# Three-layer compressed feature-interaction network with a top MLP, batch 1024

A Trainium2 kernel in raw Bass, and a series of changes to it. Each change is traced through the code, then its result is given.

The kernel handles 1024 rows in eight groups of 128, each cut into four blocks of 32 rows and 20 steps per block. GpSimd gathers 39 embedding rows per sample, the scalar and tensor engines turn them into `x0`, and sync copies shifted rows of `x0` into `x0_shifted`, so that `product` on the vector engine forms layer 0's pairwise products. `high` and `low` split each product into two parts for three matmuls into `ps_x1`; layer 1 runs through five PSUM banks, whose contents the scalar and vector engines scale into `terms` and GpSimd sums. Pair sums then feed layer 2 and a three-layer MLP, one group later. Each engine runs its own program, and counting semaphores alone order the engines and the reuse of buffers such as `prods`, `ps_misc` and `e_rows`.

## The inputs

The reference program's inputs, by name, type and shape:

~~~text
dense_ctx: float32 [1024, 16]
ids: int32 [1024, 39]
tbl_0: float32 [125000, 16]
tbl_1: float32 [125000, 16]
tbl_2: float32 [125000, 16]
tbl_3: float32 [1000, 16]
tbl_4: float32 [125000, 16]
tbl_5: float32 [1250, 16]
tbl_6: float32 [12500, 16]
tbl_7: float32 [12500, 16]
tbl_8: float32 [1000, 16]
tbl_9: float32 [125000, 16]
tbl_10: float32 [1250, 16]
tbl_11: float32 [1000, 16]
tbl_12: float32 [1000, 16]
tbl_13: float32 [1250, 16]
tbl_14: float32 [1250, 16]
tbl_15: float32 [1250, 16]
tbl_16: float32 [125000, 16]
tbl_17: float32 [12500, 16]
tbl_18: float32 [12500, 16]
tbl_19: float32 [125000, 16]
tbl_20: float32 [1250, 16]
tbl_21: float32 [12500, 16]
tbl_22: float32 [1250, 16]
tbl_23: float32 [1250, 16]
tbl_24: float32 [1250, 16]
tbl_25: float32 [1250, 16]
tbl_26: float32 [125000, 16]
tbl_27: float32 [12500, 16]
tbl_28: float32 [125000, 16]
tbl_29: float32 [1250, 16]
tbl_30: float32 [12500, 16]
tbl_31: float32 [125000, 16]
tbl_32: float32 [1250, 16]
tbl_33: float32 [1000, 16]
tbl_34: float32 [125000, 16]
tbl_35: float32 [125000, 16]
tbl_36: float32 [1250, 16]
tbl_37: float32 [1000, 16]
tbl_38: float32 [125000, 16]
W_top1: float32 [400, 512]
b_top1: float32 [512]
W_top2: float32 [512, 256]
b_top2: float32 [256]
W_top3: float32 [256, 1]
L0_rec_W0: float32 [128, 1521]
L0_rec_b0: float32 [128]
L0_rec_W1: float32 [128, 4992]
L0_rec_b1: float32 [128]
L0_rec_W2: float32 [128, 4992]
L0_rec_b2: float32 [128]
~~~

## The kernel

This version passes the check below.

~~~python
from contextlib import ExitStack
import numpy as np
import concourse.bass as bass
from concourse import mybir
F32 = mybir.dt.float32
F32R = mybir.dt.float32r
I32 = mybir.dt.int32
U32 = mybir.dt.uint32
ALU = mybir.AluOpType
ACT = mybir.ActivationFunctionType
AX = mybir.AxisListType
P = 128
NF = 39
D = 16
H = 128
B = 1024
GROUP = 128
GROUPS = B // GROUP
BLOCK = 32
BLOCKS = GROUP // BLOCK
COLS = BLOCK * D
TILE = P // D
TILES = BLOCK // TILE
PAIRS = TILES // 2
CHUNKS = 10
STEPS = PAIRS * CHUNKS
SHIFTS = NF // 2 + 1
ROWS0 = 3 * NF
CHUNKS0 = -(-SHIFTS // 3)
NP2 = NF + 1
FIELDS = [range(4 * c, min(4 * c + 4, NF)) for c in range(CHUNKS)]
ACT_CHUNKS = (1, 3, 5, 7, 9)
TERMS = sum(len(FIELDS[c]) for c in ACT_CHUNKS)
DVE_UPTO, ACT_UPTO = [0], [0]
for c, f in enumerate(FIELDS):
    DVE_UPTO.append(DVE_UPTO[-1] + 2 * len(f) * (c not in ACT_CHUNKS))
    ACT_UPTO.append(ACT_UPTO[-1] + 2 * len(f) * (c in ACT_CHUNKS))
PER_PAIR = DVE_UPTO[-1]
PRODUCT_AT = {0: 0, 2: 1, 4: 2, 6: 3, 8: 4, 10: 5, 12: 6}
HIGH_AT = {1: 0, 3: 1, 5: 2, 7: 3, 9: 4, 11: 5, 13: 6}
LOW_AT = {2: 0, 4: 1, 6: 2, 8: 3, 10: 4, 12: 5, 14: 6}
LAYER0_AT = {5: 0, 7: 1, 9: 2, 11: 3, 13: 4, 15: 5, 16: 6}
TOP1_AT = [2, 4, 6, 13]
PARTS = 5
EARLY = [range(0, 5), range(5, 10)]
REST = [range(i, min(i + 6, NF)) for i in range(10, NF, 6)]
def shifts0(c):
    return range(3 * c, min(3 * c + 3, SHIFTS))
def bank(c, q):
    return (2 * c + q) % PARTS
def rows0(c):
    return NF * len(shifts0(c))
def build(nc, t):
    ctx = ExitStack()
    with ctx:
        def sb(name, shape, dt=F32):
            return ctx.enter_context(nc.sbuf_tensor(name, shape, dt))
        def ps(name, shape):
            return ctx.enter_context(nc.psum_tensor(name, shape, F32))
        def sem(name):
            return ctx.enter_context(nc.semaphore(name))
        w1_hi = sb("w1_hi", [P, NF, H], F32R)
        w1_lo = sb("w1_lo", [P, NF, H], F32R)
        w2 = sb("w2", [P, NF, H])
        w0_hi = sb("w0_hi", [ROWS0, CHUNKS0, H], F32R)
        w0_lo = sb("w0_lo", [ROWS0, CHUNKS0, H], F32R)
        ident = sb("ident", [P, P])
        own_row = sb("own_row", [P, TILE])
        bias0 = sb("bias0", [P, 1])
        bias1 = sb("bias1", [P, H])
        bias2 = sb("bias2", [P, 1])
        bias2_sum = sb("bias2_sum", [P, 1])
        wt1 = sb("wt1", [P, 3, 512])
        wt1_dense = sb("wt1_dense", [D, 512])
        wt2 = sb("wt2", [P, 4, 256])
        wt3 = sb("wt3", [P, 2])
        bt1 = sb("bt1", [P, 4])
        bt2 = sb("bt2", [P, 2])
        ids = sb("ids", [P, NF], I32)
        gathered = sb("gathered", [P, NF, D])
        e_rows = sb("e_rows", [P, D, ROWS0])
        x0 = sb("x0", [ROWS0, COLS])
        x0_shifted = sb("x0_shifted", [ROWS0, CHUNKS0, COLS])
        x0_t = [sb(f"x0_t{i}", [P, TILES, NF]) for i in range(2)]
        x0_blocks = [sb(f"x0_blocks{i}", [P, TILES, NP2, TILE]) for i in range(2)]
        prods = [sb(f"prods{i}", [ROWS0, COLS]) for i in range(2)]
        prods_hi = [sb(f"prods_hi{i}", [ROWS0, COLS], F32R) for i in range(2)]
        prods_lo = [sb(f"prods_lo{i}", [ROWS0, COLS], F32R) for i in range(2)]
        x1 = sb("x1", [P, COLS])
        x1_hi = [sb(f"x1_hi{i}", [P, COLS], F32R) for i in range(2)]
        x1_lo = [sb(f"x1_lo{i}", [P, COLS], F32R) for i in range(2)]
        terms = [[sb(f"terms{i}{q}", [P, TERMS + 1, H]) for q in range(2)] for i in range(2)]
        w0_raw, w0_mirror = (x[0:ROWS0, 0:CHUNKS0, :] for x in terms[0])
        pair_sums = sb("pair_sums", [P, NP2, GROUP])
        w1_raw = pair_sums
        z0 = sb("z0", [P, GROUP])
        z_top = sb("z_top", [P, 3, GROUP])
        dense = sb("dense", [D, GROUP])
        h1 = sb("h1", [P, 4, GROUP])
        h2 = sb("h2", [P, 2, GROUP])
        y = sb("y", [1, GROUP])
        parts = [ps(f"part{i}", [P, 512]) for i in range(PARTS)]
        ps_x1 = ps("ps_x1", [P, 512])
        ps_misc = ps("ps_misc", [P, 512])
        ps_top = ps("ps_top", [P, 512])
        s_w1 = sem("w1_loaded")
        s_w0 = sem("w0_loaded")
        s_const = sem("constants_loaded")
        s_top_w = sem("top_weights_loaded")
        s_ids = sem("ids_loaded")
        s_gathered = sem("tables_gathered")
        s_w1hi = sem("w1_hi_ready")
        s_w1lo = sem("w1_lo_ready")
        s_w0sum = sem("w0_folded")
        s_w0hi = sem("w0_hi_ready")
        s_w0lo = sem("w0_lo_ready")
        s_b2 = sem("bias2_sum_ready")
        s_ones = sem("own_row_columns_ready")
        s_erows = sem("e_rows_ready")
        s_turned = sem("x0_turned")
        s_x0 = sem("x0_ready")
        s_turned_t = sem("x0_t_turned")
        s_x0t = sem("x0_t_ready")
        s_blocks = sem("x0_blocks_ready")
        s_shifted = [sem(f"x0_shifted{c}_loaded") for c in range(CHUNKS0)]
        s_prods = sem("products_ready")
        s_high = sem("products_hi_ready")
        s_low = sem("products_lo_ready")
        s_l0 = sem("layer0_matmuls")
        s_x1 = sem("x1_ready")
        s_x1hi = sem("x1_hi_ready")
        s_x1lo = sem("x1_lo_ready")
        s_z0 = sem("z0_ready")
        s_part = sem("part_full")
        s_acc = sem("vector_terms_added")
        s_term = sem("scalar_terms_ready")
        s_tree = sem("gpsimd_sums")
        s_folds = sem("vector_folds")
        s_x2 = sem("x2_ready")
        s_p2 = sem("pair_sums_done")
        s_p2out = sem("pair_sums_stored")
        s_ztop = sem("z_top_copies")
        s_z2 = sem("z2_done")
        s_z2out = sem("z2_stored")
        s_dense = sem("dense_loaded")
        s_h1 = sem("h1_done")
        s_h1out = sem("h1_stored")
        s_h2 = sem("h2_done")
        s_h2out = sem("h2_stored")
        s_y = sem("y_done")
        s_yout = sem("y_copied")
        s_stored = sem("y_written")
        s_met = sem("transposes_begun")
        s_begun = sem("gathers_begun")
        def some(count):
            return not isinstance(count, int) or count > 0
        def tile(q, n):
            return slice((2 * n + q) * P, (2 * n + q + 1) * P)
        block = ctx.enter_context(nc.Block())
        @block.sync
        def _(sp):
            sp.dma_start(ids[:], t["ids"][0:GROUP, :]).then_inc(s_ids, 16)
            sp.dma_start(ident[:], t["ident"]).then_inc(s_const, 16)
            sp.dma_start(own_row[:], t["own_row"]).then_inc(s_const, 16)
            sp.dma_start(bias0[:], t["b0"]).then_inc(s_const, 16)
            sp.dma_start(bias1[:], t["b1"].to_broadcast([P, H])).then_inc(s_const, 16)
            sp.dma_start(bias2[:], t["b2"]).then_inc(s_const, 16)
            sp.dma_start(w1_raw[:, 0:NF, :], t["w1"]).then_inc(s_w1, 16)
            sp.dma_start(w0_raw, t["w0"]).then_inc(s_w0, 16)
            sp.dma_start(w0_mirror, t["w0_mirror"]).then_inc(s_w0, 16)
            sp.dma_start(w2[:], t["w2"]).then_inc(s_top_w, 16)
            sp.dma_start(wt1[:], t["wt1"]).then_inc(s_top_w, 16)
            sp.dma_start(wt1_dense[:], t["wt1_dense"]).then_inc(s_top_w, 16)
            sp.dma_start(wt2[:], t["wt2"]).then_inc(s_top_w, 16)
            sp.dma_start(wt3[:], t["wt3"]).then_inc(s_top_w, 16)
            sp.dma_start(bt1[:], t["bt1"]).then_inc(s_top_w, 16)
            sp.dma_start(bt2[:], t["bt2"]).then_inc(s_top_w, 16)
            def shift(m):
                sp.wait_ge(s_x0, m + 1)
                for c in range(CHUNKS0):
                    for i, s in enumerate(shifts0(c)):
                        sp.dma_start(x0_shifted[i * NF:(i + 1) * NF, c, :],
                                     x0[s:s + NF, :]).then_inc(s_shifted[c], 16)
            def group(g, first, last, before_last):
                n = BLOCKS * g
                shift(n + 2)
                shift(n + 3)
                if not (last or before_last):
                    shift(n + 4)
                    sp.wait_ge(s_gathered, (g + 2) * NF * 16)
                    sp.dma_start(ids[:], t["ids"][bass.ds((g + 2) * GROUP, GROUP), :]).then_inc(s_ids, 16)
                elif before_last:
                    shift(n + 4)
                if not first:
                    sp.wait_ge(s_h1, g)
                sp.dma_start(dense[:], t["dense"][:, bass.ds(g * GROUP, GROUP)]).then_inc(s_dense, 16)
                if not last:
                    shift(n + 5)
                if not first:
                    sp.wait_ge(s_yout, g)
                    sp.dma_start(t["y"][:, bass.ds((g - 1) * GROUP, GROUP)], y[:]).then_inc(s_stored, 16)
            sp.wait_ge(s_gathered, NF * 16)
            sp.dma_start(ids[:], t["ids"][GROUP:2 * GROUP, :]).then_inc(s_ids, 16)
            shift(0)
            shift(1)
            group(0, True, False, False)
            with sp.Fori(1, GROUPS - 2) as g:
                group(g, False, False, False)
            group(GROUPS - 2, False, False, True)
            group(GROUPS - 1, False, True, False)
            sp.wait_ge(s_yout, GROUPS)
            sp.dma_start(t["y"][:, B - GROUP:B], y[:]).then_inc(s_stored, 16)
            sp.wait_ge(s_stored, 16 * GROUPS)
        @block.gpsimd
        def _(pool):
            def gather(fields):
                for f in fields:
                    pool.indirect_dma_start(
                        out=gathered[:, f, :], out_offset=None, in_=t[f"tbl_{f}"],
                        in_offset=bass.IndirectOffsetOnAxis(ap=ids[:, f:f + 1].bitcast(U32), axis=0),
                    ).then_inc(s_gathered, 16)
            def spread(par, m):
                pool.wait_ge(s_x0t, m + 1)
                if some(TILES * (m - 1)):
                    pool.wait_ge(s_p2, TILES * (m - 1))
                for i in range(TILES):
                    ins = pool.tensor_tensor(
                        x0_blocks[par][:, i, 0:NF, :],
                        x0_t[par][:, i, :].unsqueeze(2).to_broadcast([P, NF, TILE]),
                        own_row[:].unsqueeze(1).to_broadcast([P, NF, TILE]), ALU.mult)
                ins.then_inc(s_blocks, 1)
            def sums_early(u, i):
                k = 12 * u
                for q, x in enumerate(terms[i]):
                    pool.wait_ge(s_term, 2 * TERMS * u + ACT_UPTO[4] - 4 * (1 - q))
                    pool.tensor_tensor(x[:, 0:4, :], x[:, 0:4, :], x[:, 4:8, :], ALU.add).then_inc(s_tree, 1)
                for q, x in enumerate(terms[i]):
                    pool.wait_ge(s_tree, k + 1 + q)
                    pool.wait_ge(s_term, 2 * TERMS * u + ACT_UPTO[6] - 4 * (1 - q))
                    pool.tensor_tensor(x[:, 0:4, :], x[:, 0:4, :], x[:, 8:12, :], ALU.add).then_inc(s_tree, 1)
                for q, x in enumerate(terms[i]):
                    pool.wait_ge(s_tree, k + 3 + q)
                    pool.tensor_tensor(x[:, 0:2, :], x[:, 0:2, :], x[:, 2:4, :], ALU.add).then_inc(s_tree, 1)
                for q, x in enumerate(terms[i]):
                    pool.wait_ge(s_tree, k + 5 + q)
                    pool.tensor_tensor(x[:, 0, :], x[:, 0, :], x[:, 1, :], ALU.add).then_inc(s_tree, 1)
            def sums_late(u, i):
                k = 12 * u + 8
                for q, x in enumerate(terms[i]):
                    pool.wait_ge(s_folds, 2 * u + 1 + q)
                    pool.tensor_tensor(x[:, 12:14, :], x[:, 12:14, :], x[:, 14:16, :], ALU.add).then_inc(s_tree, 1)
                for q, x in enumerate(terms[i]):
                    pool.wait_ge(s_tree, k + 1 + q)
                    pool.tensor_tensor(x[:, 12, :], x[:, 12, :], x[:, 13, :], ALU.add).then_inc(s_tree, 1)
                for q, x in enumerate(terms[i]):
                    pool.wait_ge(s_tree, k + 3 + q)
                    pool.tensor_tensor(x[:, 0, :], x[:, 0, :], x[:, 12, :], ALU.add).then_inc(s_x2, 1)
            pool.wait_ge(s_ids, 16)
            gather(range(NF))
            pool.wait_ge(s_const, 16 * 5)
            for par in range(2):
                for i in range(TILES):
                    pool.tensor_copy(x0_blocks[par][:, i, NF, :], own_row[:]).then_inc(s_ones, 1)
            spread(0, 0)
            def gather_first(g):
                pool.wait_ge(s_ids, 16 * (g + 1))
                pool.wait_ge(s_erows, g)
                pool.sem_inc(s_begun, 1)
                gather(EARLY[0])
            gather_first(1)
            gather(EARLY[1])
            def group(g, last, before_last):
                for blk in range(BLOCKS):
                    n = BLOCKS * g + blk
                    for p in range(PAIRS):
                        i = PAIRS * blk + p
                        if not last and i < len(REST):
                            gather(REST[i])
                        if not last and not before_last and blk == BLOCKS - 1:
                            if p == 0:
                                gather_first(g + 2)
                            else:
                                gather(EARLY[p])
                        sums_early(PAIRS * n + p, p)
                        sums_late(PAIRS * n + p, p)
                        if p == 0 and not (last and blk == BLOCKS - 1):
                            spread((blk + 1) % 2, n + 1)
            group(0, False, False)
            with pool.Fori(1, GROUPS - 2) as g:
                group(g, False, False)
            group(GROUPS - 2, False, True)
            group(GROUPS - 1, True, False)
        @block.scalar
        def _(act):
            def erows(g):
                act.wait_ge(s_gathered, (g + 1) * NF * 16)
                if some(BLOCKS * g):
                    act.wait_ge(s_turned, BLOCKS * g)
                act.activation(e_rows[:].rearrange("p d (r j) -> p d r j", r=3),
                               gathered[:].rearrange("p j d -> p d j").unsqueeze(2).to_broadcast([P, D, 3, NF]),
                               ACT.Copy).then_inc(s_erows, 1)
            def store_x0(m):
                act.wait_ge(s_turned, m + 1)
                if some(CHUNKS0 * m):
                    act.wait_ge(s_prods, CHUNKS0 * m)
                src = ps_misc[0:ROWS0, :].rearrange("p (d b) -> p b d", d=D)
                act.activation(x0[:].rearrange("p (b d) -> p b d", d=D), src, ACT.Copy).then_inc(s_x0, 1)
            def high(m, c):
                k = CHUNKS0 * m + c
                act.wait_ge(s_prods, k + 1)
                if c >= 2:
                    act.wait_ge(s_l0, k - 1)
                elif some(m):
                    act.wait_ge(s_l0, CHUNKS0 * m)
                r = rows0(c)
                act.activation(prods_hi[c % 2][0:r, :], prods[c % 2][0:r, :], ACT.Copy).then_inc(s_high, 1)
            def store_x0t(par, m):
                act.wait_ge(s_turned_t, m + 1)
                act.activation(x0_t[par][:].rearrange("p i j -> p (i j)"), ps_misc[:, 0:TILES * NF],
                               ACT.Copy).then_inc(s_x0t, 1)
            def store_x1(par, m):
                act.wait_ge(s_l0, CHUNKS0 * (m + 1))
                if some(m):
                    act.wait_ge(s_z0, m)
                act.activation(x1_hi[par][:], ps_x1[:], ACT.Identity, bias=bias0[:]).then_inc(s_x1hi, 1)
                act.activation(x1[:], ps_x1[:], ACT.Identity, bias=bias0[:]).then_inc(s_x1, 1)
            def store_pair_sums(i, col):
                act.wait_ge(s_p2, i + 1)
                act.activation(pair_sums[:, :, bass.ds(col, TILE)],
                               ps_misc[:, 0:NP2 * TILE].rearrange("p (j b) -> p j b", b=TILE),
                               ACT.Copy).then_inc(s_p2out, 1)
            def multiply(v, c, p, par):
                for q in range(2):
                    act.wait_ge(s_part, 2 * v + 1 + q)
                    for n, j in enumerate(FIELDS[c]):
                        act.activation(terms[p][q][:, ACT_UPTO[c] // 2 + n, :], parts[bank(c, q)][:, n * H:(n + 1) * H],
                                       ACT.Copy, scale=x0_t[par][:, 2 * p + q, j:j + 1]).then_inc(s_term, 1)
            def store_z1(g):
                act.wait_ge(s_p2out, (g + 1) * GROUP // TILE)
                act.activation(z_top[:, 1, :], pair_sums[:, NF, :], ACT.Copy).then_inc(s_ztop, 1)
            def store_z2(g):
                act.wait_ge(s_z2, g + 1)
                act.activation(z_top[:, 2, :], ps_top[:, 0:GROUP], ACT.Identity,
                               bias=bias2_sum[:]).then_inc(s_z2out, 1)
            def store_h1(g):
                act.wait_ge(s_h1, g + 1)
                for i in range(4):
                    act.activation(h1[:, i, :], ps_top[:, i * GROUP:(i + 1) * GROUP], ACT.Relu,
                                   bias=bt1[:, i:i + 1]).then_inc(s_h1out, 1)
            def store_h2(g):
                act.wait_ge(s_h2, g + 1)
                for i in range(2):
                    act.activation(h2[:, i, :], ps_top[:, i * GROUP:(i + 1) * GROUP], ACT.Relu,
                                   bias=bt2[:, i:i + 1]).then_inc(s_h2out, 1)
            def store_y(g):
                act.wait_ge(s_y, g + 1)
                if some(16 * g):
                    act.wait_ge(s_stored, 16 * g)
                act.activation(y[:], ps_top[0:1, 0:GROUP], ACT.Copy).then_inc(s_yout, 1)
            act.wait_ge(s_const, 16 * 5)
            act.mul(bias2_sum[:], bias2[:], float(D)).then_inc(s_b2, 1)
            act.wait_ge(s_b2, 1)
            act.wait_ge(s_w1, 16)
            act.activation(w1_hi[:], w1_raw[:, 0:NF, :], ACT.Copy).then_inc(s_w1hi, 1)
            erows(0)
            store_x0(0)
            act.wait_ge(s_w0sum, 1)
            act.activation(w0_hi[:], w0_raw, ACT.Copy).then_inc(s_w0hi, 1)
            store_x0t(0, 0)
            for c in range(CHUNKS0):
                high(0, c)
            store_x0(1)
            store_x1(0, 0)
            def group(g, first, last):
                for blk in range(BLOCKS):
                    n = BLOCKS * g + blk
                    more = not (last and blk == BLOCKS - 1)
                    for s in range(STEPS):
                        p, c = divmod(s, CHUNKS)
                        if c in ACT_CHUNKS:
                            multiply(STEPS * n + s, c, p, blk % 2)
                        if s in HIGH_AT and more:
                            high(n + 1, HIGH_AT[s])
                        if s == 15 and not (last and blk >= BLOCKS - 2):
                            store_x0(n + 2)
                        if s in (9, 10) and not (first and blk == 0):
                            col = (BLOCK * blk - BLOCK + (s - 7) * TILE) % GROUP
                            store_pair_sums(TILES * n - 11 + s, col)
                        if s == 4 and more:
                            store_x0t((blk + 1) % 2, n + 1)
                        if s == 10 and blk == 0 and not first:
                            store_z1(g - 1)
                        if s == 16 and more:
                            store_x1((blk + 1) % 2, n + 1)
                        if s in (18, 19):
                            store_pair_sums(TILES * n + s - 18, BLOCK * blk + (s - 18) * TILE)
                        if s == 14 and blk == 2 and not last:
                            erows(g + 1)
                        if s == 6 and blk == 3:
                            act.wait_ge(s_z0, n + 1)
                            if not first:
                                act.wait_ge(s_h1, g)
                            act.activation(z_top[:, 0, :], z0[:], ACT.Copy).then_inc(s_ztop, 1)
                        if not first:
                            if blk == 0 and s == 18:
                                store_z2(g - 1)
                            if blk == 1 and s == TOP1_AT[-1] + 1:
                                store_h1(g - 1)
                            if blk == 2 and s == 11:
                                store_h2(g - 1)
                            if blk == 3 and s == 8:
                                store_y(g - 1)
            group(0, True, False)
            with act.Fori(1, GROUPS - 1) as g:
                group(g, False, False)
            group(GROUPS - 1, False, True)
            for q in range(2):
                store_pair_sums(B // TILE - 2 + q, GROUP - (2 - q) * TILE)
            store_z1(GROUPS - 1)
            store_z2(GROUPS - 1)
            store_h1(GROUPS - 1)
            store_h2(GROUPS - 1)
            store_y(GROUPS - 1)
        @block.vector
        def _(dve):
            def product(m, c):
                k = CHUNKS0 * m + c
                dve.wait_ge(s_shifted[c], 16 * len(shifts0(c)) * (m + 1))
                if c == 0:
                    dve.wait_ge(s_x0, m + 1)
                r = rows0(c)
                if c >= 2:
                    dve.wait_ge(s_low, k - 1)
                elif some(m):
                    dve.wait_ge(s_low, CHUNKS0 * m)
                dve.tensor_tensor(prods[c % 2][0:r, :], x0_shifted[0:r, c, :], x0[0:r, :], ALU.mult).then_inc(s_prods, 1)
            def low(m, c):
                dve.wait_ge(s_high, CHUNKS0 * m + c + 1)
                dve.wait_ge(s_prods, CHUNKS0 * m + c + 1)
                r = rows0(c)
                dve.tensor_tensor(prods_lo[c % 2][0:r, :], prods[c % 2][0:r, :], prods_hi[c % 2][0:r, :].bitcast(F32),
                                  ALU.subtract).then_inc(s_low, 1)
            def split_x1(par, m):
                dve.wait_ge(s_x1, m + 1)
                dve.wait_ge(s_x1hi, m + 1)
                dve.tensor_tensor(x1_lo[par][:], x1[:], x1_hi[par][:].bitcast(F32),
                                  ALU.subtract).then_inc(s_x1lo, 1)
            def sum_x1(m, col):
                dve.tensor_reduce(z0[:, bass.ds(col, BLOCK)], x1[:].rearrange("p (b d) -> p b d", d=D),
                                  AX.X, ALU.add).then_inc(s_z0, 1)
            def fold_late(u, p):
                for q, x in enumerate(terms[p]):
                    dve.wait_ge(s_term, 2 * TERMS * (u + 1) - 3 * (1 - q))
                    dve.wait_ge(s_acc, PER_PAIR * (u + 1) - 1 + q)
                    dve.tensor_tensor(x[:, 12:16, :], x[:, 12:16, :], x[:, 16:20, :], ALU.add).then_inc(s_folds, 1)
            def add_terms(u, c, p, par):
                k = PER_PAIR * u + DVE_UPTO[c]
                for n, j in enumerate(FIELDS[c]):
                    for q in range(2):
                        if n == 0:
                            dve.wait_ge(s_part, 2 * (CHUNKS * u + c) + 1 + q)
                        if c or n:
                            dve.wait_ge(s_acc, k + 2 * n + q - 1)
                        total = terms[p][q][:, TERMS, :]
                        dve.scalar_tensor_tensor(
                            out=total, in0=parts[bank(c, q)][:, n * H:(n + 1) * H],
                            scalar=x0_t[par][:, 2 * p + q, j:j + 1], in1=total if c or n else bias1[:],
                            op0=ALU.mult, op1=ALU.add).then_inc(s_acc, 1)
            dve.wait_ge(s_w0, 32)
            dve.tensor_tensor(w0_raw, w0_raw, w0_mirror, ALU.add).then_inc(s_w0sum, 1)
            dve.wait_ge(s_w1hi, 1)
            dve.tensor_tensor(w1_lo[:], w1_raw[:, 0:NF, :], w1_hi[:].bitcast(F32), ALU.subtract).then_inc(s_w1lo, 1)
            dve.wait_ge(s_w0hi, 1)
            dve.tensor_tensor(w0_lo[:], w0_raw, w0_hi[:].bitcast(F32), ALU.subtract).then_inc(s_w0lo, 1)
            product(0, 0)
            for c in range(CHUNKS0):
                if c + 1 < CHUNKS0:
                    product(0, c + 1)
                low(0, c)
            split_x1(0, 0)
            sum_x1(0, 0)
            dve.wait_ge(s_const, 16 * 5)
            dve.wait_ge(s_x0t, 1)
            def group(g, first, last):
                for blk in range(BLOCKS):
                    n = BLOCKS * g + blk
                    more = not (last and blk == BLOCKS - 1)
                    for s in range(STEPS):
                        p, c = divmod(s, CHUNKS)
                        if c not in ACT_CHUNKS:
                            add_terms(PAIRS * n + p, c, p, blk % 2)
                        if c == 0 and not (first and blk == 0 and s == 0):
                            fold_late(PAIRS * n + p - 1, 1 - p)
                        if not more:
                            continue
                        if s in PRODUCT_AT:
                            product(n + 1, PRODUCT_AT[s])
                        if s in LOW_AT:
                            low(n + 1, LOW_AT[s])
                        if s == 16:
                            split_x1((blk + 1) % 2, n + 1)
                        if s == 18:
                            if blk == BLOCKS - 1:
                                dve.wait_ge(s_ztop, 2 * g + 1)
                            sum_x1(n + 1, BLOCK * ((blk + 1) % BLOCKS))
            group(0, True, False)
            with dve.Fori(1, GROUPS - 1) as g:
                group(g, False, False)
            group(GROUPS - 1, False, True)
            fold_late(PAIRS * BLOCKS * GROUPS - 1, 1)
        @block.tensor
        def _(pe):
            def turn_x0(blk, m):
                pe.wait_ge(s_erows, m // BLOCKS + 1 if isinstance(m, int) else erow_count[0])
                if some(m):
                    pe.wait_ge(s_x0t, m)
                if some(TILES * (m - 2)):
                    pe.wait_ge(s_p2out, TILES * (m - 2))
                pe.sem_inc(s_met, 1)
                r = slice(BLOCK * blk, BLOCK * (blk + 1))
                for d in range(D):
                    ins = pe.transpose(ps_misc[0:ROWS0, d * BLOCK:(d + 1) * BLOCK], e_rows[r, d, :], ident[r, r])
                ins.then_inc(s_turned, 1)
            def turn_x0t(m):
                pe.wait_ge(s_x0, m + 1)
                if some(TILES * (m - 1) - 2):
                    pe.wait_ge(s_p2out, TILES * (m - 1) - 2)
                pe.sem_inc(s_met, 1)
                for i in range(TILES):
                    ins = pe.transpose(ps_misc[:, i * NF:(i + 1) * NF], x0[0:NF, i * P:(i + 1) * P],
                                       ident[0:NF, 0:NF])
                ins.then_inc(s_turned_t, 1)
            def layer0(m, c):
                if c == 0 and some(m):
                    pe.wait_ge(s_x1, m)
                r = rows0(c)
                pe.wait_ge(s_high, CHUNKS0 * m + c + 1)
                pe.matmul(ps_x1[:], w0_hi[0:r, c, :], prods_hi[c % 2][0:r, :], start=(c == 0), stop=False)
                pe.matmul(ps_x1[:], w0_lo[0:r, c, :], prods_hi[c % 2][0:r, :], start=False, stop=False)
                pe.wait_ge(s_low, CHUNKS0 * m + c + 1)
                pe.matmul(ps_x1[:], w0_hi[0:r, c, :], prods_lo[c % 2][0:r, :], start=False,
                          stop=(c == CHUNKS0 - 1)).then_inc(s_l0, 1)
            def layer1(u, c, p, par):
                w = len(FIELDS[c]) * H
                f = slice(FIELDS[c][0], FIELDS[c][-1] + 1)
                for q in range(2):
                    q2 = 1 - q
                    back = (PARTS + 1 - 2 * q) // 2
                    c2, u2 = (c - back) % CHUNKS, u - (c < back)
                    if c2 in ACT_CHUNKS:
                        count = 2 * TERMS * u2 + ACT_UPTO[c2 + 1] - len(FIELDS[c2]) * (1 - q2)
                        if some(count):
                            pe.wait_ge(s_term, count)
                    else:
                        count = PER_PAIR * u2 + DVE_UPTO[c2 + 1] - 1 + q2
                        if some(count):
                            pe.wait_ge(s_acc, count)
                    out = parts[bank(c, q)][:, 0:w]
                    hi = x1_hi[par][:, tile(q, p)]
                    lo = x1_lo[par][:, tile(q, p)]
                    pe.matmul(out, hi, w1_hi[:, f, :], start=True, stop=False)
                    pe.matmul(out, hi, w1_lo[:, f, :], start=False, stop=False)
                    if c == 0 and p == 0 and q == 0:
                        pe.wait_ge(s_x1lo, u // PAIRS + 1 if isinstance(u, int) else block_count[0])
                    pe.matmul(out, lo, w1_hi[:, f, :], start=False, stop=True).then_inc(s_part, 1)
            def sum_pairs(i, par, k, p, q, m):
                pe.wait_ge(s_x2, i + 1)
                if some(i):
                    pe.wait_ge(s_p2out, i)
                pe.matmul(ps_misc[:, 0:NP2 * TILE], terms[p][q][:, 0, :],
                          x0_blocks[par][:, k, :, :].rearrange("p j b -> p (j b)"), start=True,
                          stop=True).then_inc(s_p2, 1)
            def z2(g, js):
                if js[0] == 0:
                    pe.wait_ge(s_p2out, (g + 1) * GROUP // TILE)
                    if some(g):
                        pe.wait_ge(s_yout, g)
                for j in js:
                    ins = pe.matmul(ps_top[:, 0:GROUP], w2[:, j, :], pair_sums[:, j, :], start=(j == 0),
                                    stop=(j == NF - 1))
                if js[-1] == NF - 1:
                    ins.then_inc(s_z2, 1)
            def top1(g, i, last):
                if i == 0:
                    pe.wait_ge(s_z2out, g + 1)
                    pe.wait_ge(s_ztop, 2 * g + 2)
                    pe.wait_ge(s_dense, 16 * (g + 1))
                out = ps_top[:, i * GROUP:(i + 1) * GROUP]
                for k in range(3):
                    pe.matmul(out, wt1[:, k, i * P:(i + 1) * P], z_top[:, k, :], start=(k == 0), stop=False)
                ins = pe.matmul(out, wt1_dense[:, i * P:(i + 1) * P], dense[:], start=False, stop=True)
                if i == 3:
                    ins.then_inc(s_h1, 1)
            def top2(g, i):
                if i == 0:
                    pe.wait_ge(s_h1out, 4 * (g + 1))
                for k in range(4):
                    ins = pe.matmul(ps_top[:, i * GROUP:(i + 1) * GROUP], wt2[:, k, i * P:(i + 1) * P],
                                    h1[:, k, :], start=(k == 0), stop=(k == 3))
                if i == 1:
                    ins.then_inc(s_h2, 1)
            def top3(g):
                pe.wait_ge(s_h2out, 2 * (g + 1))
                for k in range(2):
                    ins = pe.matmul(ps_top[0:1, 0:GROUP], wt3[:, k:k + 1], h2[:, k, :], start=(k == 0),
                                    stop=(k == 1))
                ins.then_inc(s_y, 1)
            erow_count = [1]
            block_count = [1]
            pe.wait_ge(s_const, 16 * 5)
            turn_x0(0, 0)
            turn_x0t(0)
            pe.wait_ge(s_w0lo, 1)
            pe.wait_ge(s_w0sum, 1)
            for c in range(CHUNKS0):
                layer0(0, c)
            turn_x0(1, 1)
            pe.wait_ge(s_x1hi, 1)
            pe.wait_ge(s_w1lo, 1)
            pe.wait_ge(s_top_w, 16 * 7)
            Z2_STEP = 6
            def group(g, first, last):
                for blk in range(BLOCKS):
                    n = BLOCKS * g + blk
                    more = not (last and blk == BLOCKS - 1)
                    par, nxt = blk % 2, (blk + 1) % 2
                    erow_count[0] = g + 1 + (blk + 2) // BLOCKS
                    block_count[0] = n + 1
                    for s in range(STEPS):
                        p, c = divmod(s, CHUNKS)
                        layer1(PAIRS * n + p, c, p, par)
                        if s == 15 and not (last and blk >= BLOCKS - 2):
                            turn_x0((blk + 2) % BLOCKS, n + 2)
                        if s in LAYER0_AT and more:
                            layer0(n + 1, LAYER0_AT[s])
                        if s in (9, 10) and not (first and blk == 0):
                            if s == 9 and more:
                                pe.wait_ge(s_x0t, n + 2)
                            sum_pairs(TILES * n - 11 + s, nxt, s - 7, 1, s - 9, n - 1)
                        if s == 3 and more:
                            turn_x0t(n + 1)
                        if s in (18, 19):
                            if s == 18:
                                pe.wait_ge(s_blocks, n + 1)
                                if not (last and blk >= BLOCKS - 2):
                                    pe.wait_ge(s_x0, n + 3)
                            sum_pairs(TILES * n + s - 18, par, s - 18, 0, s - 18, n)
                        if not first:
                            if blk == 0 and 11 <= s < 18:
                                z2(g - 1, range((s - 11) * Z2_STEP, min(NF, (s - 10) * Z2_STEP)))
                            if blk == 1 and s in TOP1_AT:
                                top1(g - 1, TOP1_AT.index(s), last)
                            if blk == 2 and s in (5, 7):
                                top2(g - 1, (s - 5) // 2)
                            if blk == 3 and s == 5:
                                top3(g - 1)
                    if more:
                        pe.wait_ge(s_x1hi, n + 2)
            group(0, True, False)
            with pe.Fori(1, GROUPS - 1) as g:
                group(g, False, False)
            group(GROUPS - 1, False, True)
            g = GROUPS - 1
            for q in range(2):
                sum_pairs(B // TILE - 2 + q, 1, 2 + q, 1, q, 0)
            z2(g, range(NF))
            for i in range(4):
                top1(g, i, True)
            for i in range(2):
                top2(g, i)
            top3(g)
def kernel(**inputs):
    import concourse.bacc as bacc
    from concourse.bass_utils import run_bass_kernel_spmd as run
    x = {k: np.asarray(v) for k, v in inputs.items()}
    first = np.tile(np.arange(NF), 3 * CHUNKS0)
    shift = np.repeat(np.arange(3 * CHUNKS0), NF)
    second = (first + shift) % NF
    W0 = x["L0_rec_W0"].reshape(H, NF, NF)
    used = (shift < SHIFTS)[:, None]
    w0 = np.where(used, W0[:, first, second].T, np.float32(0))
    mirror = np.where(used & (shift > 0)[:, None], W0[:, second, first].T, np.float32(0))
    def chunks0(a):
        return a.reshape(CHUNKS0, ROWS0, H).transpose(1, 0, 2)
    arrays = {
        "ids": x["ids"],
        "dense": x["dense_ctx"].T,
        "ident": np.eye(P, dtype=np.float32),
        "own_row": np.repeat(np.eye(TILE, dtype=np.float32), D, axis=0),
        "w0": chunks0(w0),
        "w0_mirror": chunks0(mirror),
        "w1": x["L0_rec_W1"].reshape(H, NF, H).transpose(2, 1, 0),
        "w2": x["L0_rec_W2"].reshape(H, NF, H).transpose(2, 1, 0),
        "b0": x["L0_rec_b0"].reshape(H, 1),
        "b1": x["L0_rec_b1"].reshape(1, H),
        "b2": x["L0_rec_b2"].reshape(H, 1),
        "wt1": x["W_top1"][:3 * P].reshape(3, P, 512).transpose(1, 0, 2),
        "wt1_dense": x["W_top1"][3 * P:],
        "wt2": x["W_top2"].reshape(4, P, 256).transpose(1, 0, 2),
        "wt3": x["W_top3"].reshape(2, P).T,
        "bt1": x["b_top1"].reshape(4, P).T,
        "bt2": x["b_top2"].reshape(2, P).T,
    }
    arrays.update({f"tbl_{f}": x[f"tbl_{f}"] for f in range(NF)})
    nc = bacc.Bacc("TRN2", target_bir_lowering=False, num_devices=1)
    given, t = {}, {}
    for name, a in arrays.items():
        a = np.ascontiguousarray(a)
        given[f"in_{name}"] = a
        t[name] = nc.dram_tensor(f"in_{name}", a.shape, mybir.dt.from_np(a.dtype), kind="ExternalInput").ap()
    t["y"] = nc.dram_tensor("out_y", (1, B), F32, kind="ExternalOutput").ap()
    build(nc, t)
    r = run(nc, [given], core_ids=[0])
    return r.results[0]["out_y"].reshape(B, 1)
~~~

## The check

Each version is built for the chip and then run in the instruction-level simulator with its race detector on. The run must end, and the outputs must be finite and agree with the reference within bounds. A version can fail by a data race (a PSUM bank conflict among them), a semaphore race, a deadlock, NaN or inf, wrong values, a read of memory that it has not written, or a refusal by the build. The simulator fills memory that was never written with NaN and refuses most reads of bytes that still belong to an earlier tile.

## Change 1, to the kernel above

~~~diff
--- before.py
+++ after.py
@@ -429,10 +429,6 @@
                 if c == 0:
                     dve.wait_ge(s_x0, m + 1)
                 r = rows0(c)
-                if c >= 2:
-                    dve.wait_ge(s_low, k - 1)
-                elif some(m):
-                    dve.wait_ge(s_low, CHUNKS0 * m)
                 dve.tensor_tensor(prods[c % 2][0:r, :], x0_shifted[0:r, c, :], x0[0:r, :], ALU.mult).then_inc(s_prods, 1)
             def low(m, c):
                 dve.wait_ge(s_high, CHUNKS0 * m + c + 1)
~~~

The change deletes the s_low waits that product made before writing prods[c % 2], leaving its waits on s_shifted and s_x0. Two things are to be checked: whether every low that reads prods[c % 2] has finished on the vector engine before product rewrites it, and whether the s_high wait inside low still orders the scalar engine's read in high before that rewrite.

The vector prologue issues `product(0, 0)`, `product(0, 1)`, `low(0, 0)`, `product(0, 2)`. `low(0, 0)` reads `prods[0]`, and `product(0, 2)` writes the same 117 rows. Before that write the vector queue now waits only for `s_shifted[2]` at 48, three DMAs of 16 each; `s_x0` is awaited for c = 0 alone. The newest vector completion it has awaited is `s_prods` at 1, inside `low(0, 0)`, which covers `product(0, 0)`. `low(0, 0)` raises `s_low` to 1, but no vector line reads `s_low` any more.

Issue in queue order is not completion. The Trainium skill's page "VectorE: DVE Perf Modes" calls the DRAIN a start-to-start gap and not a data-visibility fence. Its stale results concern a read after a write; this is a write after a read, and the race detector wants a semaphore here as well.

`high(0, 0)` raises `s_high` to 1 after reading `prods[0]`. `low(0, 0)` awaits that count ahead of `product(0, 2)`, so the scalar read is ordered. The read in `low(0, 0)` against the rewrite of `prods[0]` is a data race.

Verdict: it fails with a data race.

Result: the version failed with a data race.

~~~text
RaceCondition: Single-core race (core 0)
WRITE(prods0) without proper synchronization with prior op READ(prods0) which is DVE instruction #6, but this WRITE is only synchronized with DVE instructions through #4.
Prior Instruction I-4515 : DVE TensorTensor wait:S[products_ready]>=1 out=[dt.float32r@prods_lo0_set:[[512, 117], [1, 512]]] in=[dt.float32@prods0_set:[[512, 117], [1, 512]], dt.float32@prods_hi0_set:[[512, 117], [1, 512]]] op=AluOpType.subtract  update:S[products_lo_ready]++1
Current Instruction I-4517 : DVE TensorTensor wait:S[x0_shifted2_loaded]>=48 out=[dt.float32@prods0_set:[[512, 117], [1, 512]]] in=[dt.float32@x0_shifted_set+1024:[[3584, 117], [1, 512]], dt.float32@x0_set:[[512, 117], [1, 512]]] op=AluOpType.mult  update:S[products_ready]++1
~~~

## Change 2, to the kernel above

~~~diff
--- before.py
+++ after.py
@@ -78,7 +78,7 @@
         bt2 = sb("bt2", [P, 2])
         ids = sb("ids", [P, NF], I32)
         gathered = sb("gathered", [P, NF, D])
-        e_rows = sb("e_rows", [P, D, ROWS0])
+        e_rows = sb("e_rows", [P, D, NF])
         x0 = sb("x0", [ROWS0, COLS])
         x0_shifted = sb("x0_shifted", [ROWS0, CHUNKS0, COLS])
         x0_t = [sb(f"x0_t{i}", [P, TILES, NF]) for i in range(2)]
@@ -296,9 +296,7 @@
                 act.wait_ge(s_gathered, (g + 1) * NF * 16)
                 if some(BLOCKS * g):
                     act.wait_ge(s_turned, BLOCKS * g)
-                act.activation(e_rows[:].rearrange("p d (r j) -> p d r j", r=3),
-                               gathered[:].rearrange("p j d -> p d j").unsqueeze(2).to_broadcast([P, D, 3, NF]),
-                               ACT.Copy).then_inc(s_erows, 1)
+                act.activation(e_rows[:], gathered[:].rearrange("p j d -> p d j"), ACT.Copy).then_inc(s_erows, 1)
             def store_x0(m):
                 act.wait_ge(s_turned, m + 1)
                 if some(CHUNKS0 * m):
@@ -519,7 +517,8 @@
                 pe.sem_inc(s_met, 1)
                 r = slice(BLOCK * blk, BLOCK * (blk + 1))
                 for d in range(D):
-                    ins = pe.transpose(ps_misc[0:ROWS0, d * BLOCK:(d + 1) * BLOCK], e_rows[r, d, :], ident[r, r])
+                    ins = pe.transpose(ps_misc[0:ROWS0, d * BLOCK:(d + 1) * BLOCK],
+                                       e_rows[r, d, :].unsqueeze(1).to_broadcast([BLOCK, 3, NF]), ident[r, r])
                 ins.then_inc(s_turned, 1)
             def turn_x0t(m):
                 pe.wait_ge(s_x0, m + 1)
~~~

The change stores one copy of the fields in e_rows instead of three and has turn_x0 read it through a broadcast view. Two things are to be checked: whether pe.transpose takes the [BLOCK, 3, NF] stride-zero view as the ROWS0 columns its ps_misc output needs, and whether the rows of x0 keep the three-fold field order that shift and product read.

`turn_x0` passes its data as the first input of `pe.transpose`. The Trainium skill's page "TensorE: Matmul & The Clock Gate" gives a transpose as `out = in.T @ identity` and a matmul as `lhsT.T @ rhs`, so the data is the stationary operand. That operand is K partitions by one free dimension of columns. The new view has 32 partitions and two free dimensions: 3 repeats at step 0 and 39 fields at step 1. They merge into one only if the outer step is 39 elements, and it is 0. The count 3 × 39 = 117 equals `ROWS0`, but no single step describes these columns. The build therefore refuses the first transpose of `turn_x0(0, 0)`, the tensor program's first compute call.

The view lists field j at position 39r + j, the order that the three stored copies had. `shift` reads `x0[s:s + NF, :]` with s up to 19, so up to row 57, and `product` reads up to row 116. The order is right, but the instruction that would produce it cannot be built.

Verdict: the build refuses it.

Result: the version was refused by the build.

~~~text
AssertionError: matmul: the stationary operand (lhsT) lowers to [[624, 32], [0, 3], [1, 39]], which must be a [K, M] pattern with exactly one free dimension (got 3 dims including the partition dim); slice or rearrange lhsT so its free dims merge (the compiler back end: "RHS AP can only have one free dimension")
  line 711, in kernel: build(nc, t)
  line 509, in build: @block.tensor
  line 610, in _: turn_x0(0, 0)
  line 520, in turn_x0: ins = pe.transpose(ps_misc[0:ROWS0, d * BLOCK:(d + 1) * BLOCK],
~~~

## Change 3, to the kernel above

~~~diff
--- before.py
+++ after.py
@@ -36,10 +36,10 @@
     DVE_UPTO.append(DVE_UPTO[-1] + 2 * len(f) * (c not in ACT_CHUNKS))
     ACT_UPTO.append(ACT_UPTO[-1] + 2 * len(f) * (c in ACT_CHUNKS))
 PER_PAIR = DVE_UPTO[-1]
-PRODUCT_AT = {0: 0, 2: 1, 4: 2, 6: 3, 8: 4, 10: 5, 12: 6}
-HIGH_AT = {1: 0, 3: 1, 5: 2, 7: 3, 9: 4, 11: 5, 13: 6}
-LOW_AT = {2: 0, 4: 1, 6: 2, 8: 3, 10: 4, 12: 5, 14: 6}
-LAYER0_AT = {5: 0, 7: 1, 9: 2, 11: 3, 13: 4, 15: 5, 16: 6}
+PRODUCT_AT = {2: 1, 4: 2, 6: 3, 8: 4, 12: 5, 13: 6}
+HIGH_AT = {0: 0, 3: 1, 5: 2, 7: 3, 9: 4, 13: 5, 14: 6}
+LOW_AT = {1: 0, 4: 1, 6: 2, 8: 3, 10: 4, 14: 5, 15: 6}
+LAYER0_AT = {2: [0], 5: [1], 7: [2], 9: [3], 11: [4], 16: [5, 6]}
 TOP1_AT = [2, 4, 6, 13]
 PARTS = 5
 EARLY = [range(0, 5), range(5, 10)]
@@ -186,10 +186,9 @@
                 shift(n + 2)
                 shift(n + 3)
                 if not (last or before_last):
-                    shift(n + 4)
                     sp.wait_ge(s_gathered, (g + 2) * NF * 16)
                     sp.dma_start(ids[:], t["ids"][bass.ds((g + 2) * GROUP, GROUP), :]).then_inc(s_ids, 16)
-                elif before_last:
+                if not last:
                     shift(n + 4)
                 if not first:
                     sp.wait_ge(s_h1, g)
@@ -383,9 +382,9 @@
                             high(n + 1, HIGH_AT[s])
                         if s == 15 and not (last and blk >= BLOCKS - 2):
                             store_x0(n + 2)
-                        if s in (9, 10) and not (first and blk == 0):
-                            col = (BLOCK * blk - BLOCK + (s - 7) * TILE) % GROUP
-                            store_pair_sums(TILES * n - 11 + s, col)
+                        if s in (8, 10) and not (first and blk == 0):
+                            col = (BLOCK * blk - BLOCK + (s // 2 - 2) * TILE) % GROUP
+                            store_pair_sums(TILES * n - 6 + s // 2, col)
                         if s == 4 and more:
                             store_x0t((blk + 1) % 2, n + 1)
                         if s == 10 and blk == 0 and not first:
@@ -394,7 +393,7 @@
                             store_x1((blk + 1) % 2, n + 1)
                         if s in (18, 19):
                             store_pair_sums(TILES * n + s - 18, BLOCK * blk + (s - 18) * TILE)
-                        if s == 14 and blk == 2 and not last:
+                        if s == 12 and blk == 2 and not last:
                             erows(g + 1)
                         if s == 6 and blk == 3:
                             act.wait_ge(s_z0, n + 1)
@@ -448,11 +447,11 @@
             def sum_x1(m, col):
                 dve.tensor_reduce(z0[:, bass.ds(col, BLOCK)], x1[:].rearrange("p (b d) -> p b d", d=D),
                                   AX.X, ALU.add).then_inc(s_z0, 1)
-            def fold_late(u, p):
-                for q, x in enumerate(terms[p]):
-                    dve.wait_ge(s_term, 2 * TERMS * (u + 1) - 3 * (1 - q))
-                    dve.wait_ge(s_acc, PER_PAIR * (u + 1) - 1 + q)
-                    dve.tensor_tensor(x[:, 12:16, :], x[:, 12:16, :], x[:, 16:20, :], ALU.add).then_inc(s_folds, 1)
+            def fold_late(u, p, q):
+                x = terms[p][q]
+                dve.wait_ge(s_term, 2 * TERMS * (u + 1) - 3 * (1 - q))
+                dve.wait_ge(s_acc, PER_PAIR * (u + 1) - 1 + q)
+                dve.tensor_tensor(x[:, 12:16, :], x[:, 12:16, :], x[:, 16:20, :], ALU.add).then_inc(s_folds, 1)
             def add_terms(u, c, p, par):
                 k = PER_PAIR * u + DVE_UPTO[c]
                 for n, j in enumerate(FIELDS[c]):
@@ -479,6 +478,7 @@
                 low(0, c)
             split_x1(0, 0)
             sum_x1(0, 0)
+            product(1, 0)
             dve.wait_ge(s_const, 16 * 5)
             dve.wait_ge(s_x0t, 1)
             def group(g, first, last):
@@ -489,8 +489,8 @@
                         p, c = divmod(s, CHUNKS)
                         if c not in ACT_CHUNKS:
                             add_terms(PAIRS * n + p, c, p, blk % 2)
-                        if c == 0 and not (first and blk == 0 and s == 0):
-                            fold_late(PAIRS * n + p - 1, 1 - p)
+                        if c in (0, 2) and not (first and blk == 0 and p == 0):
+                            fold_late(PAIRS * n + p - 1, 1 - p, c // 2)
                         if not more:
                             continue
                         if s in PRODUCT_AT:
@@ -503,11 +503,14 @@
                             if blk == BLOCKS - 1:
                                 dve.wait_ge(s_ztop, 2 * g + 1)
                             sum_x1(n + 1, BLOCK * ((blk + 1) % BLOCKS))
+                        if s == 19 and not (last and blk >= BLOCKS - 2):
+                            product(n + 2, 0)
             group(0, True, False)
             with dve.Fori(1, GROUPS - 1) as g:
                 group(g, False, False)
             group(GROUPS - 1, False, True)
-            fold_late(PAIRS * BLOCKS * GROUPS - 1, 1)
+            for q in range(2):
+                fold_late(PAIRS * BLOCKS * GROUPS - 1, 1, q)
         @block.tensor
         def _(pe):
             def turn_x0(blk, m):
@@ -612,9 +615,9 @@
             turn_x0t(0)
             pe.wait_ge(s_w0lo, 1)
             pe.wait_ge(s_w0sum, 1)
+            turn_x0(1, 1)
             for c in range(CHUNKS0):
                 layer0(0, c)
-            turn_x0(1, 1)
             pe.wait_ge(s_x1hi, 1)
             pe.wait_ge(s_w1lo, 1)
             pe.wait_ge(s_top_w, 16 * 7)
@@ -631,12 +634,13 @@
                         layer1(PAIRS * n + p, c, p, par)
                         if s == 15 and not (last and blk >= BLOCKS - 2):
                             turn_x0((blk + 2) % BLOCKS, n + 2)
-                        if s in LAYER0_AT and more:
-                            layer0(n + 1, LAYER0_AT[s])
-                        if s in (9, 10) and not (first and blk == 0):
-                            if s == 9 and more:
+                        if more:
+                            for c0 in LAYER0_AT.get(s, ()):
+                                layer0(n + 1, c0)
+                        if s in (8, 10) and not (first and blk == 0):
+                            if s == 8 and more:
                                 pe.wait_ge(s_x0t, n + 2)
-                            sum_pairs(TILES * n - 11 + s, nxt, s - 7, 1, s - 9, n - 1)
+                            sum_pairs(TILES * n - 6 + s // 2, nxt, s // 2 - 2, 1, s // 2 - 4, n - 1)
                         if s == 3 and more:
                             turn_x0t(n + 1)
                         if s in (18, 19):
~~~

The change reschedules layer 0, issues each block's first product one block early, splits fold_late by q, and moves several pair-sum, shift, erows and turn_x0 calls. Two things are to be checked: whether product(n + 2, 0) finds x0 and x0_shifted loaded and prods[0] free, and whether sum_pairs at step 8 can get its s_x2 count without a cycle of waits.

`product(n + 2, 0)`, vector step 19 of block n, waits for `s_shifted[0]` at 48(n + 3), `s_x0` at n + 3 and `s_low` at 7(n + 2). `store_x0(n + 2)`, scalar step 15, gives `s_x0` after 7(n + 2) products, the last at vector step 13; `shift(n + 2)` follows it. The shift now behind the `s_gathered` wait has m = 4g + 4, whose `x0` needs those gathers through `erows(g + 1)`. `prods[0]` was last read for c = 6: `low(n + 1, 6)`, step 15, awaits `high(n + 1, 6)` and brings `s_low` to 7(n + 2). With `product(1, 0)` in the prologue, each product is issued once, in counting order.

`sum_pairs` at step 8 has i = 4n - 2 and awaits `s_x2` at 4n - 1, from `sums_late(2n - 1)`. That needs `s_folds` at 4n - 1 and 4n, from vector steps 0 and 2. Those folds use terms finished in block n - 1. Between them `low(n + 1, 0)` needs `high` at scalar step 0 and a product issued in block n - 1, and `add_terms` needs parts of tensor steps up to 2. Nothing there waits for tensor step 8, so no circle closes.

Verdict: it passes the check.

Result: the version passed the check.

## Change 4, on top of change 3

~~~diff
--- before.py
+++ after.py
@@ -361,15 +361,15 @@
             act.wait_ge(s_b2, 1)
             act.wait_ge(s_w1, 16)
             act.activation(w1_hi[:], w1_raw[:, 0:NF, :], ACT.Copy).then_inc(s_w1hi, 1)
+            act.wait_ge(s_w0sum, 1)
+            act.activation(w0_hi[:], w0_raw, ACT.Copy).then_inc(s_w0hi, 1)
             erows(0)
             store_x0(0)
-            act.wait_ge(s_w0sum, 1)
-            act.activation(w0_hi[:], w0_raw, ACT.Copy).then_inc(s_w0hi, 1)
             store_x0t(0, 0)
             for c in range(CHUNKS0):
                 high(0, c)
+            store_x1(0, 0)
             store_x0(1)
-            store_x1(0, 0)
             def group(g, first, last):
                 for blk in range(BLOCKS):
                     n = BLOCKS * g + blk
@@ -382,9 +382,9 @@
                             high(n + 1, HIGH_AT[s])
                         if s == 15 and not (last and blk >= BLOCKS - 2):
                             store_x0(n + 2)
-                        if s in (8, 10) and not (first and blk == 0):
-                            col = (BLOCK * blk - BLOCK + (s // 2 - 2) * TILE) % GROUP
-                            store_pair_sums(TILES * n - 6 + s // 2, col)
+                        if s in (9, 10) and not (first and blk == 0):
+                            col = (BLOCK * blk - BLOCK + (s - 7) * TILE) % GROUP
+                            store_pair_sums(TILES * n - 11 + s, col)
                         if s == 4 and more:
                             store_x0t((blk + 1) % 2, n + 1)
                         if s == 10 and blk == 0 and not first:
~~~

The change reorders the scalar engine's prologue and moves its first store_pair_sums in a block from step 8 to step 9. Two things are to be checked: whether s_l0 can reach the count store_x1(0, 0) awaits before store_x0(1) has run, and whether store_pair_sums at steps 9 and 10 matches the sums and ps_misc reuse of sum_pairs at steps 8 and 10.

`store_x1(0, 0)` waits for `s_l0` at 7, one increment per `layer0(0, c)`. Ahead of those, the tensor engine runs `turn_x0(1, 1)`, which needs `s_erows` at 1 and `s_x0t` at 1, both from scalar lines before the `high` loop. Each `layer0(0, c)` needs `s_high` and `s_low` at c + 1. `high` needs `s_prods` at c + 1 and, from c = 2, `s_l0` at c - 1; `product(0, c)` needs block 0's `x0` and shifts and, from c = 2, `s_low` at c - 1. None of these waits asks for `s_x0` at 2, so `s_l0` reaches 7. `store_x0(1)` then finds `ps_misc` intact, because `turn_x0t(1)` waits for `s_x0` at 2.

`sum_pairs` makes sums 4n - 2 and 4n - 1 at tensor steps 8 and 10. `TILES * n - 11 + s` gives the same two at scalar steps 9 and 10, in columns at offsets 16 and 24 of the previous block. The second sum waits for `s_p2out` at 4n - 1, raised by the store at scalar step 9. Step 9's tensor work writes `parts` and `ps_x1`, so `ps_misc` keeps the first sum until it is stored.

Verdict: it passes the check.

Result: the version passed the check.

## Change 5, on top of change 3

~~~diff
--- before.py
+++ after.py
@@ -186,9 +186,10 @@
                 shift(n + 2)
                 shift(n + 3)
                 if not (last or before_last):
+                    shift(n + 4)
                     sp.wait_ge(s_gathered, (g + 2) * NF * 16)
                     sp.dma_start(ids[:], t["ids"][bass.ds((g + 2) * GROUP, GROUP), :]).then_inc(s_ids, 16)
-                if not last:
+                elif before_last:
                     shift(n + 4)
                 if not first:
                     sp.wait_ge(s_h1, g)
@@ -361,15 +362,15 @@
             act.wait_ge(s_b2, 1)
             act.wait_ge(s_w1, 16)
             act.activation(w1_hi[:], w1_raw[:, 0:NF, :], ACT.Copy).then_inc(s_w1hi, 1)
+            act.wait_ge(s_w0sum, 1)
+            act.activation(w0_hi[:], w0_raw, ACT.Copy).then_inc(s_w0hi, 1)
             erows(0)
             store_x0(0)
-            act.wait_ge(s_w0sum, 1)
-            act.activation(w0_hi[:], w0_raw, ACT.Copy).then_inc(s_w0hi, 1)
             store_x0t(0, 0)
             for c in range(CHUNKS0):
                 high(0, c)
+            store_x1(0, 0)
             store_x0(1)
-            store_x1(0, 0)
             def group(g, first, last):
                 for blk in range(BLOCKS):
                     n = BLOCKS * g + blk
~~~

The change puts shift(n + 4) ahead of the next ids load in sync's group and reorders the scalar engine's prologue. Two things are to be checked: whether s_x0 can reach the count shift(n + 4) awaits without the ids load now queued behind it, and whether store_x1(0, 0) can complete before store_x0(1) has run.

`shift(n + 4)` in group g has m = 4g + 4 and waits for `s_x0` at 4g + 5, from `store_x0(4g + 4)` in block 4g + 2, step 15. That waits for `turn_x0`, which waits for `erows(g + 1)` at scalar step 12, which needs `s_gathered` at 624(g + 2). These gathers read group g + 1's ids, load number g + 2, which sync issued in its prologue for g = 0 and one group earlier otherwise. The load now behind the shift is number g + 3. Only `gather_first(g + 2)` awaits it, in block 4g + 3, after the GpSimd sums that block 4g + 2 uses. `ids` is still overwritten only behind `s_gathered` at 624(g + 2).

`store_x1(0, 0)` waits for `s_l0` at 7. The tensor engine issues `turn_x0(1, 1)` first, which needs `s_erows` and `s_x0t` at 1, then seven `layer0(0, c)`, which need the `high` and `low` of block 0. Those need block 0's products and shifts, which rest on `store_x0(0)`. Nothing on this path awaits `s_x0` at 2, so `store_x0(1)` can follow.

Verdict: it passes the check.

Result: the version passed the check.

## Change 6, on top of change 3

~~~diff
--- before.py
+++ after.py
@@ -36,10 +36,13 @@
     DVE_UPTO.append(DVE_UPTO[-1] + 2 * len(f) * (c not in ACT_CHUNKS))
     ACT_UPTO.append(ACT_UPTO[-1] + 2 * len(f) * (c in ACT_CHUNKS))
 PER_PAIR = DVE_UPTO[-1]
-PRODUCT_AT = {2: 1, 4: 2, 6: 3, 8: 4, 12: 5, 13: 6}
-HIGH_AT = {0: 0, 3: 1, 5: 2, 7: 3, 9: 4, 13: 5, 14: 6}
-LOW_AT = {1: 0, 4: 1, 6: 2, 8: 3, 10: 4, 14: 5, 15: 6}
-LAYER0_AT = {2: [0], 5: [1], 7: [2], 9: [3], 11: [4], 16: [5, 6]}
+PRODUCT_AT = {0: 0, 2: 1, 4: 2, 6: 3, 8: 4, 12: 5, 13: 6}
+HIGH_AT = {1: 0, 3: 1, 5: 2, 7: 3, 9: 4, 13: 5, 14: 6}
+LOW_AT = {3: 0, 5: 1, 7: 2, 9: 3, 11: 4, 14: 5, 15: 6}
+LAYER0_AT = {5: [0], 7: [1], 9: [2], 12: [3], 13: [4], 16: [5, 6]}
+ALL = (0, slice(0, GROUP))
+HEAD = (0, slice(0, GROUP - BLOCK))
+REAR = (1, slice(GROUP - BLOCK, GROUP))
 TOP1_AT = [2, 4, 6, 13]
 PARTS = 5
 EARLY = [range(0, 5), range(5, 10)]
@@ -157,6 +160,8 @@
         def tile(q, n):
             return slice((2 * n + q) * P, (2 * n + q + 1) * P)
         block = ctx.enter_context(nc.Block())
+        def top_out(i, rows):
+            return (ps_x1 if rows[0] else ps_top)[:, i * GROUP + rows[1].start:i * GROUP + rows[1].stop]
         @block.sync
         def _(sp):
             sp.dma_start(ids[:], t["ids"][0:GROUP, :]).then_inc(s_ids, 16)
@@ -361,15 +366,15 @@
             act.wait_ge(s_b2, 1)
             act.wait_ge(s_w1, 16)
             act.activation(w1_hi[:], w1_raw[:, 0:NF, :], ACT.Copy).then_inc(s_w1hi, 1)
+            act.wait_ge(s_w0sum, 1)
+            act.activation(w0_hi[:], w0_raw, ACT.Copy).then_inc(s_w0hi, 1)
             erows(0)
             store_x0(0)
-            act.wait_ge(s_w0sum, 1)
-            act.activation(w0_hi[:], w0_raw, ACT.Copy).then_inc(s_w0hi, 1)
             store_x0t(0, 0)
             for c in range(CHUNKS0):
                 high(0, c)
+            store_x1(0, 0)
             store_x0(1)
-            store_x1(0, 0)
             def group(g, first, last):
                 for blk in range(BLOCKS):
                     n = BLOCKS * g + blk
~~~

The change rewrites the layer 0 step tables, adds a few constants and the helper top_out, and reorders the scalar engine's prologue. Two things are to be checked: whether PRODUCT_AT and the separate product(1, 0) and product(n + 2, 0) calls together issue each product once, as s_prods counts assume, and whether the new LAYER0_AT steps satisfy the s_l0 waits in high without deadlock.

`PRODUCT_AT` now starts with `0: 0`, while `product(1, 0)` in the prologue and `product(n + 2, 0)` at step 19 remain. `product(1, 0)` is thus issued in the prologue and again at step 0 of block 0. The first issue raises `s_prods` to 8. `high(1, 0)`, scalar step 1, waits for `s_prods` at 8 and `s_l0` at 7, needs no second issue, and reads `prods[0]`. The second issue writes `prods[0]` behind `s_x0` at 2, `s_shifted[0]` at 96 and `s_low` at 7. The latest scalar instruction these cover is `store_x0(1)`, so the write is unordered against that read: a data race.

This rewrite stores equal values, so alone it leaves the contents of `prods[0]` as they were. The extra increment does more: `s_prods` reaches 9 without `product(1, 1)`, and `high(1, 1)` trusts 9. It stands at step 3, after this race.

The `s_l0` waits close no circle: `high` for c = 2 to 6 at steps 5, 7, 9, 13, 14 needs `layer0` chunks 0 to 4 at steps 5, 7, 9, 12, 13.

Verdict: it fails with a data race.

Result: the version failed with a data race.

~~~text
RaceCondition: Single-core race (core 0)
WRITE(prods0) without proper synchronization with prior op READ(prods0) which is Activation instruction #25, but this WRITE is only synchronized with Activation instructions through #16.
Prior Instruction I-2413 : ACT Activation wait:S[layer0_matmuls]>=7 out=[dt.float32r@prods_hi0_set:[[512, 117], [1, 512]]] in=[dt.float32@prods0_set:[[512, 117], [1, 512]], 0, 1, 0] func=ActivationFunctionType.Copy  update:S[products_hi_ready]++1
Current Instruction I-4578 : DVE TensorTensor wait:S[products_lo_ready]>=7 out=[dt.float32@prods0_set:[[512, 117], [1, 512]]] in=[dt.float32@x0_shifted_set:[[3584, 117], [1, 512]], dt.float32@x0_set:[[512, 117], [1, 512]]] op=AluOpType.mult  update:S[products_ready]++1
~~~
